# A change to a kernel

A Trainium2 kernel in raw Bass. Each change is traced through the code before it is run; then its result is given, and at the end why.

## The inputs

From the reference program:

~~~python
kernel_name = 'mk_adaln_d1_jaxref_r8_d071d9'
_drawn_inputs = setup_inputs
def setup_inputs(seed: int=0):
    np.random.seed(seed)
    _w = jnp.asarray
    def _L0_attn_setup():
        import jax, jax.numpy as jnp
        import numpy as np
        BLOCK_H = 32
        BLOCK_W = 32
        N_FEAT = 512
        K_FEAT = 512
        key = jax.random.key(seed)
        k1, k2, k3 = jax.random.split(key, 3)
        data = jax.random.normal(k1, (4, 128, K_FEAT), dtype=jnp.float32)
        weight = jax.random.normal(k2, (N_FEAT, K_FEAT), dtype=jnp.float32) * 0.02
        nb, kb = (N_FEAT // BLOCK_H, K_FEAT // BLOCK_W)
        block_pattern = jax.random.randint(k3, (nb, kb), 0, 2, dtype=jnp.int32)
        mask = jnp.repeat(jnp.repeat(block_pattern, BLOCK_H, axis=0), BLOCK_W, axis=1)
        return {'data': data, 'weight': weight, 'mask': mask}
    _L0_attn_in = _L0_attn_setup()
    def _L0_ffn_setup():
        import jax, jax.numpy as jnp
        import numpy as np
        HIDDEN = 512
        INTER = 1376
        SPARSITY = 0.5
        def _ternary_weight(key, out_dim, in_dim, sparsity):
            k_mask, k_sign = jax.random.split(key)
            nonzero = jax.random.bernoulli(k_mask, 1.0 - sparsity, (out_dim, in_dim))
            sign = jnp.where(jax.random.bernoulli(k_sign, 0.5, (out_dim, in_dim)), 1.0, -1.0)
            return (nonzero * sign).astype(jnp.float32)
        key = jax.random.key(seed)
        kx, kg, ku, kd, ksg, ksu, ksd = jax.random.split(key, 7)
        x = jax.random.normal(kx, (4, 256, HIDDEN), dtype=jnp.float32)
        Wg = _ternary_weight(kg, INTER, HIDDEN, SPARSITY)
        Wu = _ternary_weight(ku, INTER, HIDDEN, SPARSITY)
        Wd = _ternary_weight(kd, HIDDEN, INTER, SPARSITY)
        ag = jax.random.uniform(ksg, (INTER,), dtype=jnp.float32, minval=0.5, maxval=1.5) / np.sqrt(HIDDEN)
        au = jax.random.uniform(ksu, (INTER,), dtype=jnp.float32, minval=0.5, maxval=1.5) / np.sqrt(HIDDEN)
        ad = jax.random.uniform(ksd, (HIDDEN,), dtype=jnp.float32, minval=0.5, maxval=1.5) / np.sqrt(INTER)
        return {'x': x, 'Wg': Wg, 'Wu': Wu, 'Wd': Wd, 'ag': ag, 'au': au, 'ad': ad}
    _L0_ffn_in = _L0_ffn_setup()
    _L0_c = _w((lambda *s: np.random.randn(*s).astype(np.float32) * 0.05)(2, 512))
    _L0_wmod = _w((lambda *s: np.random.randn(*s).astype(np.float32) * 0.05)(512, 6 * 512) * 512 ** (-0.5))
    _d = {'L0_attn_data': _L0_attn_in['data'], 'L0_attn_weight': _L0_attn_in['weight'], 'L0_attn_mask': _L0_attn_in['mask'], 'L0_ffn_Wg': _L0_ffn_in['Wg'], 'L0_ffn_Wu': _L0_ffn_in['Wu'], 'L0_ffn_Wd': _L0_ffn_in['Wd'], 'L0_ffn_ag': _L0_ffn_in['ag'], 'L0_ffn_au': _L0_ffn_in['au'], 'L0_ffn_ad': _L0_ffn_in['ad'], 'L0_c': _L0_c, 'L0_wmod': _L0_wmod}
    _x0 = _d['L0_attn_data']
    _d['L0_attn_data'] = jax.random.normal(jax.random.fold_in(jax.random.key(seed), 1), (2, 512, 512), dtype=_x0.dtype)
    del _x0
    return _d
def setup_inputs(seed=0):
    import zlib
    import numpy as np
    out = dict(_drawn_inputs(seed))
    spreads = {}
    factors = {'L0_ffn_ag': 3.044, 'L0_ffn_au': 3.55, 'L0_ffn_ad': 3.581}
    for name, (base, spread) in spreads.items():
        noise = np.random.default_rng([zlib.crc32(name.encode()), seed]).standard_normal(out[name].shape)
        drawn = base * np.exp(spread * noise) if base else spread * noise
        out[name] = jnp.asarray(drawn.astype(out[name].dtype))
    for name, factor in factors.items():
        out[name] = (out[name] * factor).astype(out[name].dtype)
    return out
~~~

## The kernel

This version passes the check below. Parts that the changes do not touch are left out, as marked.

~~~python
from contextlib import ExitStack
import concourse.bass as bass
from concourse import mybir
F32 = mybir.dt.float32
F32R = mybir.dt.float32r
I32 = mybir.dt.int32
U16 = mybir.dt.uint16
U8 = mybir.dt.uint8
ALU = mybir.AluOpType
ACT = mybir.ActivationFunctionType
AX_X = mybir.AxisListType.X
P = 128
D = 512
KT = D // P
NB = 2
TT = 4
SEQ = TT * P
F = 1376
C = -(-F // P)
FT = F - (C - 1) * P
BLK = 32
NBLK = D // BLK
EPS = 1e-5
GATE_MIN = 0.25
STEPS = NB * C
WARM_UP = 18
BY_POOL = 6
H1_CHUNK = C + -NB * KT * SEQ // (3 * D)
LAG = 2
SHIFT = BLK + NB
CHECKS_AT = {0: 3, 2: 1, 3: 2}
GROUPS = [(0, 5), (5, C)]
GROUP_OF = [g for g, (a, b) in enumerate(GROUPS) for _ in range(a, b)]
def gu_bank(s, u):
    return 3 if (s, u) == (1, 1) else (2 * s + u + 2) % 3
def adaln_block(nc, x, att_w, att_mask, cond, mod_ln1, mod_ln2, mod_gate, w_gu, w_gu_tail, w_down,
                scales, scales_tail, down_scale, out):
    with ExitStack() as ctx:
        def sb(name, shape, dt=F32):
            return ctx.enter_context(nc.sbuf_tensor(name, shape, dt))
        def sem(name):
            return ctx.enter_context(nc.semaphore(name))
        xt = sb("xt", [P, NB * TT, D])
        xn = sb("xn", [P, TT, D])
        ht = sb("ht", [P, NB, KT, 2, SEQ], F32R)
        hbuf = sb("hbuf", [P, 2, SEQ])
# ... lines 47 to 54 left out
        junk = sb("junk", [P, 3 * D], U8)
        scal = sb("scal", [P, C, 2])
        adc = sb("adc", [P, KT])
        gcol = sb("gcol", [P, 2, KT, NB])
# ... lines 59 to 61 left out
        ident = sb("ident", [P, P])
# ... lines 63 to 68 left out
        modc = sb("modc", [P, 2, KT, 4])
        bns = sb("bns", [P, 2 * NB, TT, 6])
        mv = sb("mv", [P, 2 * NB, TT, 2])
        veps = sb("veps", [P, 2 * NB, TT])
        rstd = sb("rstd", [P, 2 * NB, TT])
        mhalf = sb("mhalf", [P, TT])
# ... lines 75 to 78 left out
        h1 = wffn[:, H1_CHUNK:C, :].rearrange("p c n -> p (c n)")[:, 0:NB * KT * SEQ]\
# ... lines 80 to 82 left out
        def raw_gu(c, u, k):
            return wffn[:, c, (u * KT + k) * P:(u * KT + k + 1) * P]
        def raw_d(c):
            return wffn[:, c, 2 * D:3 * D]
        def whi_d(s):
            return whi_dn[:, s % 3, :]
        bank = [ctx.enter_context(nc.psum_tensor(f"bank{i}", [P, D], F32)) for i in range(8)]
        d_cond = sem("d_cond")
        d_x = [sem(f"d_x{t}") for t in range(NB * TT)]
# ... lines 92 to 96 left out
        d_ffn = [sem(f"d_ffn{c}") for c in range(C)]
        d_small = sem("d_small")
        d_out = sem("d_out")
        zeroed = sem("zeroed")
        tail_zero = sem("tail_zero")
        ident_z = sem("ident_z")
# ... lines 103 to 108 left out
        cols_ok = sem("cols_ok")
        modc_ok = sem("modc_ok")
        gate_s = sem("gate_s")
        gate_a = sem("gate_a")
        gate_m = sem("gate_m")
        gcol_ok = sem("gcol_ok")
        gate_done = sem("gate_done")
        gate_ok = sem("gate_ok")
        msum_ok = sem("msum_ok")
        blk_done = sem("blk_done")
        keep_ok = sem("keep_ok")
        masked = sem("masked")
        bn_done = sem("bn_done")
        stats_ok = sem("stats_ok")
        veps_ok = sem("veps_ok")
        rstd_ok = sem("rstd_ok")
        xn_ok = sem("xn_ok")
        xt_done = sem("xt_done")
        h_ok = sem("h_ok")
        h_hi = sem("h_hi")
        h_lo = sem("h_lo")
        att_done = sem("att_done")
        att_read = sem("att_read")
        x1_ok = sem("x1_ok")
        checked = sem("checked")
        flagv_ok = sem("flagv_ok")
        flag_done = sem("flag_done")
        flag_ok = sem("flag_ok")
        wgu_hi = sem("wgu_hi")
        wd_hi = sem("wd_hi")
        gate_mm = sem("gate_mm")
# ... lines 140 to 142 left out
        in_hi = sem("in_hi")
        in_lo = sem("in_lo")
        down_mm = sem("down_mm")
        acc_mm = sem("acc_mm")
        acc_read = sem("acc_read")
        out_ok = sem("out_ok")
        out_last = sem("out_last")
        def wait_down(eng, s):
            if s % C == C - 1:
                eng.wait_ge(acc_mm, TT * (s // C + 1))
            else:
                eng.wait_ge(down_mm, s - s // C + 1)
        block = ctx.enter_context(nc.Block())
        @block.sync
        def _(sp):
            for t in range(TT):
                sp.dma_start(xt[:, t, :], x[t * P:(t + 1) * P, :]).then_inc(d_x[t], 16)
            def load_att(k):
                sp.dma_start(maskt[:, k, :], att_mask[k * P:(k + 1) * P, :]).then_inc(d_mask[k], 16)
                sp.dma_start(modw[:, k // 2, 2 * (k % 2):2 * (k % 2) + 2, :], mod_ln1[k])\
                  .then_inc(d_ln1[k], 16)
                sp.dma_start(awork[:, k, :], att_w[k * P:(k + 1) * P, :]).then_inc(d_att[k], 16)
            def load_x(t):
                sp.dma_start(xt[:, t, :], x[t * P:(t + 1) * P, :]).then_inc(d_x[t], 16)
            for k in range(KT):
                load_att(k)
            for t in range(TT, NB * TT):
                load_x(t)
            sp.dma_start(modw[:, 2, :, :], mod_gate[0]).then_inc(d_gate[0], 16)
            sp.wait_ge(rows_done, 2)
            sp.dma_start(modw[:, 0, :, :], mod_ln2[0]).then_inc(d_ln2[0], 16)
            for c in range(C):
                if c == H1_CHUNK:
                    sp.wait_ge(att_done, NB * TT)
                if c == 1:
                    sp.wait_ge(rows_done, 4)
                    sp.dma_start(modw[:, 1, :, :], mod_ln2[1]).then_inc(d_ln2[1], 16)
                if c < C - 1:
                    sp.dma_start(wffn[:, c, 0:2 * D], w_gu[c]).then_inc(d_ffn[c], 16)
                    sp.dma_start(raw_d(c), w_down[c * P:(c + 1) * P, :]).then_inc(d_ffn[c], 16)
                else:
                    sp.wait_ge(tail_zero, 1)
                    sp.dma_start(wffn[:, c, 0:2 * D].rearrange("p (n i) -> p n i", i=P)[:, :, 0:FT],
                                 w_gu_tail).then_inc(d_ffn[c], 16)
                    sp.dma_start(wffn[0:FT, c, 2 * D:3 * D], w_down[c * P:F, :])\
                      .then_inc(d_ffn[c], 16)
                if c == 4:
                    sp.wait_ge(rows_done, KT + 1)
                    sp.dma_start(modw[:, 2, :, :], mod_gate[1]).then_inc(d_gate[1], 16)
            for n in range(BY_POOL):
                sp.wait_ge(out_ok, n + 1)
                sp.dma_start(out[n * P:(n + 1) * P, :], xt[:, n, :]).then_inc(d_out, 16)
            sp.wait_ge(d_out, 16 * NB * TT)
        @block.gpsimd
        def _(pool):
            pool.memset(ident[:, :], 0.0).then_inc(ident_z, 1)
            pool.memset(mhalf[:, :], -0.5).then_inc(ident_z, 1)
            pool.wait_ge(ident_z, 2)
            pool.affine_select(out=ident[:, :], in_=ident[:, :], compare_op=ALU.not_equal, fill=1.0,
                               base=0, pattern=[[-1, P]], channel_multiplier=1).then_inc(ident_ok, 1)
            def inverse_deviation(q, half):
                two = slice(2 * half, 2 * half + 2)
                pool.wait_ge(stats_ok, TT * q + 2 * half + 2)
                pool.tensor_scalar(veps[:, q, two], mv[:, q, two, 1], EPS, None, ALU.add)\
                    .then_inc(veps_ok, 1)
                pool.wait_ge(veps_ok, 2 * q + half + 1)
                pool.tensor_tensor(rstd[:, q, two], veps[:, q, two], mhalf[:, 0:2], ALU.pow)\
                    .then_inc(rstd_ok, 1)
            def mask_weights(k):
                pool.wait_ge(d_att[k], 16)
                pool.wait_ge(keep_ok, k + 1)
                w = awork[:, k, :].rearrange("p (b i) -> p b i", i=BLK)
                pool.tensor_tensor(w, w, keep[:, k, :].unsqueeze(2).to_broadcast([P, NBLK, BLK]),
                                   ALU.mult).then_inc(masked, 1)
            def add_to_x(b, t):
                n = b * TT + t
                pool.wait_ge(att_read, n + 1)
                pool.tensor_tensor(xt[:, n, :], xt[:, n, :], xn[:, t, :], ALU.add).then_inc(x1_ok, 1)
            inverse_deviation(0, 0)
            inverse_deviation(0, 1)
            for k in range(KT):
                mask_weights(k)
            inverse_deviation(1, 0)
            inverse_deviation(1, 1)
            for b in range(NB):
                for t in range(TT):
                    add_to_x(b, t)
                inverse_deviation(2 + b, 0)
                inverse_deviation(2 + b, 1)
                if b == 0:
                    pool.wait_ge(att_done, NB * TT)
                    pool.memset(wffn[:, C - 1, :], 0.0).then_inc(tail_zero, 1)
            for n in range(BY_POOL):
                pool.wait_ge(acc_read, n + 1)
                pool.tensor_tensor(xt[:, n, :], xt[:, n, :], xn[:, n % TT, :], ALU.add)\
                    .then_inc(out_ok, 1)
        @block.scalar
        def _(act):
            act.dma_start(condt[:, :, :], cond).then_inc(d_cond, 16)
            act.dma_start(scal[:, 0:C - 1, :], scales).then_inc(d_small, 16)
            act.dma_start(adc[:, :], down_scale).then_inc(d_small, 16)
            act.wait_ge(zeroed, 2)
            act.dma_start(scal[0:FT, C - 1, :], scales_tail).then_inc(d_small, 16)
            act.wait_ge(d_cond, 16)
            act.wait_ge(zeroed, 3)
            act.activation(sc[:, :, :].rearrange("p j (i m) -> p j i m", m=SHIFT)[:, :, :, 0:NB],
                           condt[:, :, :].unsqueeze(2).to_broadcast([P, KT, KT, NB]), ACT.Silu)\
               .then_inc(silu_c, 1)
            ROWS_BANK = [6, 6, 6, 6, 6, 2, 2, 3]
            ROWS_SLOT = [0, 1, 0, 1, 2, 0, 1, 2]
            ROWS_LAST = {2: 0, 3: 1, 5: 2, 6: 3, 7: 4}
            def copy_rows(n):
                act.wait_ge(rows_done, n + 1)
                if n in ROWS_LAST:
                    act.wait_ge(cols_done, ROWS_LAST[n] + 1)
                act.activation(rows[:, ROWS_SLOT[n], :], bank[ROWS_BANK[n]][:, 0:P], ACT.Copy)\
                   .then_inc(rows_copied, 1)
            def copy_gate(n, src):
                act.wait_ge(gate_done, n + 1)
                act.wait_ge(msum_ok, KT)
                act.activation(gates[:, n, :], src[:, :], ACT.Copy).then_inc(gate_ok, 1)
            def modulate(n):
                q, k = divmod(n, KT)
                layer, b = divmod(q, NB)
                act.wait_ge(xt_done, n + 1)
                act.wait_ge(modc_ok, k + 1 if layer == 0 else KT + 1 + k // 2)
                if q < 2:
                    dst = h1[:, b, k, :]
                else:
                    dst = hbuf[:, n % 2, :]
                    if n >= 10:
                        act.wait_ge(h_lo, n - 9)
                src = bank[4 + n % 2] if q < 2 else bank[n % 2] if q == 2 else bank[3]
                act.activation(dst, src[:, :], ACT.Identity,
                               bias=modc[:, layer, k, 2 + b:3 + b],
                               scale=modc[:, layer, k, b:b + 1]).then_inc(h_ok, 1)
            def check_chunk(c):
                act.wait_ge(d_ffn[c], 32)
                if c == C - 1:
                    act.wait_ge(tail_zero, 1)
                if c:
                    act.wait_ge(checked, c)
                low = wffn[:, c, :].bitcast(U16).rearrange("p (n h) -> p n h", h=2)[:, :, 0]
                act.activation(junk[:, :], low, ACT.Copy, accum_out=chk[:, c:c + 1])\
                   .then_inc(checked, 1)
            def round_gu(s):
                act.wait_ge(d_ffn[s % C], 32)
                if s >= 2:
                    act.wait_ge(up_mm, s - 1)
                act.activation(whi_gu[:, s % 2, :], wffn[:, s % C, 0:2 * D], ACT.Copy)\
                   .then_inc(wgu_hi, 1)
            def round_d(s):
                if s >= 3:
                    wait_down(act, s - 3)
                act.activation(whi_d(s), raw_d(s % C), ACT.Copy).then_inc(wd_hi, 1)
            for k in range(KT):
                copy_rows(k)
                modulate(k)
            check_at = iter(range(C))
            copy_rows(4)
            modulate(4)
            modulate(5)
            copy_gate(0, bank[6])
            modulate(6)
            modulate(7)
            copy_gate(1, bank[7])
            check_chunk(next(check_at))
            copy_rows(5)
            check_chunk(next(check_at))
            copy_rows(6)
            for _ in range(3):
                check_chunk(next(check_at))
            round_gu(0)
            for n in range(8, 12):
                modulate(n)
            for s in range(STEPS):
                if s + 1 < STEPS:
# ... lines 320 to 324 left out
                if s == 0:
                    act.wait_ge(d_small, 48)
                if s >= 2:
                    act.wait_ge(inner_ok, s - 1)
                act.activation(silu_g[:, s % 2, :], bank[gu_bank(s, 0)][:, :], ACT.Silu,
                               scale=scal[:, s % C, 0:1]).then_inc(silu_ok, 1)
                round_d(s)
                if s > 0:
# ... lines 333 to 342 left out
            for n in range(BY_POOL, NB * TT):
                act.wait_ge(out_last, n - BY_POOL + 1)
                act.dma_start(out[n * P:(n + 1) * P, :], xt[:, n, :]).then_inc(d_out, 16)
        @block.vector
        def _(dve):
            dve.memset(blkones[:, :], 0.0).then_inc(zeroed, 1)
            dve.memset(scal[:, C - 1, :], 0.0).then_inc(zeroed, 1)
            dve.memset(sc[:, :, :], 0.0).then_inc(zeroed, 1)
            dve.memset(oneplus[:, :], 0.0).then_inc(zeroed, 1)
            dve.wait_ge(zeroed, 4)
            for g in range(P // BLK):
                s = slice(g * BLK, (g + 1) * BLK)
                dve.memset(blkones[s, s], 1.0).then_inc(consts_ok, 1)
            dve.memset(onecol[:, :], 1.0).then_inc(consts_ok, 1)
            ones = oneplus[:, :].rearrange("p (g v b) -> p g v b", g=2, v=2)[:, :, 0, :]
            dve.memset(ones, 1.0).then_inc(consts_ok, 1)
            def stats(q, t):
                n = q * TT + t
                if q < 2:
                    dve.wait_ge(d_x[n], 16)
                else:
                    dve.wait_ge(x1_ok, n - NB * TT + 1)
                dve.bn_stats(bns[:, q, t, :], xt[:, n % (NB * TT), :]).then_inc(bn_done, 1)
                dve.wait_ge(bn_done, n + 1)
                dve.bn_aggr(mv[:, q, t, :], bns[:, q, t, :]).then_inc(stats_ok, 1)
            def normalise(q, tiles=range(TT)):
                if q:
                    dve.wait_ge(xt_done, TT * q)
                if q >= 2:
                    dve.wait_ge(x1_ok, TT * (q - 1))
                for t in tiles:
                    if t % 2 == 0:
                        dve.wait_ge(rstd_ok, 2 * q + t // 2 + 1)
                        dve.wait_ge(stats_ok, TT * q + t + 2)
                    dve.tensor_scalar(xn[:, t, :], xt[:, q % NB * TT + t, :], mv[:, q, t, 0:1],
                                      rstd[:, q, t:t + 1], ALU.subtract, ALU.mult).then_inc(xn_ok, 1)
            def sum_mask(k):
                dve.wait_ge(d_mask[k], 16)
                dve.tensor_reduce(msum[:, k, :], maskt[:, k, :].rearrange("p (b i) -> p b i", i=BLK),
                                  AX_X, ALU.add).then_inc(msum_ok, 1)
            def keep_blocks(k):
                dve.wait_ge(blk_done, k + 1)
                dve.tensor_scalar(keep[:, k, :], bank[7][:, 0:NBLK], 0.0, None, ALU.is_gt)\
                   .then_inc(keep_ok, 1)
            def sum_columns(use, count, src):
                dve.wait_ge(cols_done, use + 1)
                part = src[:, 0:P].rearrange("p (j r) -> p r j", r=BLK)[:, 0:count * NB, :]
                dve.tensor_reduce(colv[:, use, 0:count, :].rearrange("p i b -> p (i b)"), part, AX_X, ALU.add)\
                   .then_inc(cols_ok, 1)
                dve.wait_ge(cols_ok, use + 1)
            def mod_columns(n):
                use = n if n < KT else n + 1
                count = 2 if n < KT else KT
                sum_columns(use, count, bank[7 if n < KT else 7 - n])
                dve.wait_ge(consts_ok, 6)
                dst = modc[:, 0, n, :] if n < KT else \
                    modc[:, 1, 2 * (n - KT):2 * (n - KT) + 2, :].rearrange("p k v -> p (k v)")
                dve.tensor_tensor(dst, colv[:, use, 0:count, :].rearrange("p i b -> p (i b)"),
                                  oneplus[:, 0:count * NB], ALU.add).then_inc(modc_ok, 1)
            def split(n):
                b, k = divmod(n - NB * KT, KT)
                i = n - NB * KT + 1
                dve.wait_ge(h_ok, n + 1)
                dve.tensor_copy(ht[:, b, k, 0, :], hbuf[:, n % 2, :]).then_inc(h_hi, 1)
                dve.wait_ge(h_hi, i)
                dve.tensor_tensor(ht[:, b, k, 1, :], hbuf[:, n % 2, :],
                                  ht[:, b, k, 0, :].bitcast(F32), ALU.subtract).then_inc(h_lo, 1)
            def guard_gate(layer, src):
                use = KT if layer == 0 else 2 * KT - 1
                sum_columns(use, KT, src)
                g = colv[:, use, :, :]
                half_sign, gate = gscr[:, layer, :, :], gcol[:, layer, :, :]
                dve.tensor_scalar(half_sign, g, 0.0, 0.5, ALU.is_ge, ALU.subtract)\
                   .then_inc(gate_s, 1)
                dve.wait_ge(gate_s, layer + 1)
                dve.scalar_tensor_tensor(gate, half_sign, 2.0, g, ALU.mult, ALU.mult)\
                   .then_inc(gate_a, 1)
                dve.wait_ge(gate_a, layer + 1)
                dve.scalar_tensor_tensor(gate, gate, GATE_MIN, half_sign, ALU.max, ALU.mult)\
                   .then_inc(gate_m, 1)
                if layer == 1:
                    dve.wait_ge(gate_m, 2)
                    dve.wait_ge(d_small, 48)
                    dve.tensor_tensor(gate, gate, adc[:, :].unsqueeze(2).to_broadcast([P, KT, NB]),
                                      ALU.mult).then_inc(gcol_ok, 1)
            def gate_linear(b, t):
                n = b * TT + t
                dve.wait_ge(att_done, n + 1)
                dve.wait_ge(gate_ok, b + 1)
                dve.wait_ge(xt_done, TT * NB + TT * b)
                if b:
                    dve.wait_ge(x1_ok, TT)
                dve.scalar_tensor_tensor(xn[:, t, :], bank[4 * b + t][:, :], 2.0, gates[:, b, :],
                                         ALU.mult, ALU.mult).then_inc(att_read, 1)
            def flag_vector(g):
                a, z = GROUPS[g]
                dve.wait_ge(checked, z)
                dve.tensor_reduce(flagv[:, g:g + 1], chk[:, a:z], AX_X, ALU.max)\
                   .then_inc(flagv_ok, 1)
            def read_flag(g):
                dve.wait_ge(flag_done, g + 1)
                dve.tensor_scalar(flags[0:1, g:g + 1], bank[3][0:1, 0:1], 0.0, None, ALU.is_gt)\
                   .then_inc(flag_ok, 1)
            def ffn_inner(s):
                c = s % C
                if s == 0:
                    dve.wait_ge(d_small, 48)
                dve.wait_ge(up_mm, s + 1)
                dve.wait_ge(silu_ok, s + 1)
                if s >= 2:
                    dve.wait_ge(in_lo, s - 1)
                dve.scalar_tensor_tensor(inner[:, s % 2, :], bank[gu_bank(s, 1)][:, :],
                                         scal[:, c, 1:2], silu_g[:, s % 2, :],
                                         ALU.mult, ALU.mult).then_inc(inner_ok, 1)
                dve.wait_ge(inner_ok, s + 1)
# ... lines 458 to 461 left out
                dve.wait_ge(in_hi, s + 1)
                dve.tensor_tensor(lo, inner[:, s % 2, :], hi.bitcast(F32), ALU.subtract)\
                   .then_inc(in_lo, 1)
            def gate_ffn(b, t):
                n = b * TT + t
                dve.wait_ge(acc_mm, n + 1)
                dve.wait_ge(gate_ok, NB + b + 1)
                dve.wait_ge(xt_done, 4 * TT)
                if b:
                    dve.wait_ge(out_ok, TT)
                dve.scalar_tensor_tensor(xn[:, t, :], bank[4 + t][:, :], 2.0, gates[:, 2 + b, :],
                                         ALU.mult, ALU.mult).then_inc(acc_read, 1)
            for t in range(TT):
                stats(0, t)
            normalise(0, (0, 1))
            sum_mask(0)
            normalise(0, (2, 3))
            keep_blocks(0)
            mod_columns(0)
            sum_mask(1)
            keep_blocks(1)
            mod_columns(1)
            sum_mask(2)
            keep_blocks(2)
            sum_mask(3)
            mod_columns(2)
            keep_blocks(3)
            stats(1, 0)
            stats(1, 1)
            mod_columns(3)
            stats(1, 2)
            stats(1, 3)
            normalise(1)
            guard_gate(0, bank[7])
            for t in range(TT):
                gate_linear(0, t)
            for t in range(TT):
                stats(2, t)
            mod_columns(4)
            normalise(2)
            mod_columns(5)
            flag_vector(0)
            read_flag(0)
            for n in range(8, 12):
                split(n)
            for s in range(STEPS):
# ... lines 508 to 514 left out
                if s == 0:
                    stats(3, 0)
                    stats(3, 1)
                if s == 1:
                    stats(3, 2)
                    stats(3, 3)
                if s == 2:
                    normalise(3)
                if s == 3:
                    guard_gate(1, bank[3])
# ... lines 525 to 537 left out
        def _(pe):
            def mod_rows(n, count, src, dst):
                if n == 0:
                    pe.wait_ge(silu_c, 1)
                for i in range(count):
                    for j in range(KT):
                        last = pe.matmul(dst[BLK * j:BLK * (j + 1), 0:P], sc[:, j, i * BLK:(i + 1) * BLK],
                                         src(j)[:, i * P:(i + 1) * P], start=(i == 0), stop=(i == count - 1))
                last.then_inc(rows_done, 1)
            def rows_ln1(k):
                pe.wait_ge(d_ln1[k], 16)
                if k:
                    pe.wait_ge(rows_copied, k)
                m = modw[:, k // 2, 2 * (k % 2):2 * (k % 2) + 2, :].rearrange("p a n -> p (a n)")
                mod_rows(k, 2, lambda j: m[:, j * (D // 2):(j + 1) * (D // 2)], bank[6])
            def columns(slot, dst):
                pe.transpose(dst[:, 0:P], rows[:, slot, :], ident[:, :]).then_inc(cols_done, 1)
            def columns_ln1(k):
                pe.wait_ge(rows_copied, k + 1)
                pe.wait_ge(keep_ok, k + 1)
                columns(k % 2, bank[7])
            def mask_blocks(k):
                pe.wait_ge(msum_ok, k + 1)
                pe.wait_ge(consts_ok, 6)
                if k:
                    pe.wait_ge(modc_ok, k)
                pe.matmul(bank[7][:, 0:NBLK], blkones[:, :], msum[:, k, :], start=True, stop=True)\
                  .then_inc(blk_done, 1)
            def transposes(n):
                q, k = divmod(n, KT)
                dst = bank[4 + n % 2] if q < 2 else bank[n % 2] if q == 2 else bank[3]
                if k == 0:
                    pe.wait_ge(xn_ok, TT * (q + 1))
                if q == 2 and k < 2:
                    pe.wait_ge(att_read, k + 1)
                elif q == 3:
                    pe.wait_ge(h_ok, n)
                elif n >= 2:
                    pe.wait_ge(h_ok, n - 1)
                for t in range(TT):
                    last = pe.transpose(dst[:, t * P:(t + 1) * P], xn[:, t, k * P:(k + 1) * P],
                                        ident[:, :])
                last.then_inc(xt_done, 1)
            def linear(b, k, t):
                if t == 0:
                    pe.wait_ge(h_ok, TT * b + k + 1)
                    if b == 0:
                        pe.wait_ge(masked, k + 1)
                if b == 1 and k == 0:
                    if t < 2:
                        pe.wait_ge(h_ok, 7 + t)
                    else:
                        pe.wait_ge(gate_ok, t - 1)
                last = pe.matmul(bank[4 * b + t][:, :], h1[:, b, k, t * P:(t + 1) * P],
                                 awork[:, k, :], start=(k == 0), stop=(k == KT - 1))
                if k == KT - 1:
                    last.then_inc(att_done, 1)
            def gate_all(layer, b, dst):
                for k in range(KT):
                    last = pe.transpose(dst[:, k * P:(k + 1) * P],
                                        gcol[:, layer, k, b:b + 1].to_broadcast([P, P]),
                                        ident[:, :])
                last.then_inc(gate_done, 1)
            def flag_sum(g):
                pe.wait_ge(flagv_ok, g + 1)
                pe.matmul(bank[3][0:1, 0:1], flagv[:, g:g + 1], onecol[:, :], start=True, stop=True)\
                  .then_inc(flag_done, 1)
            general = []
            def load_flag(g):
                pe.wait_ge(flag_ok, g + 1)
                general.append(pe.value_load(flags[0:1, g:g + 1], min_val=0, max_val=1))
            def gate_up_product(s, u, k, part, native):
                b, c = divmod(s, C)
                w = whi_gu[:, s % 2, (u * KT + k) * P:(u * KT + k + 1) * P]
                h = ht[:, b, k, part, :]
                if native:
                    w, h = raw_gu(c, u, k), h.bitcast(F32)
                return pe.matmul(bank[gu_bank(s, u)][:, :], w, h, start=(k == 0 and part == 0),
                                 stop=(k == KT - 1 and part == 1))
            def gate_up_first():
                pe.wait_ge(wgu_hi, 1)
                pe.wait_ge(modc_ok, KT + 2)
                pe.wait_ge(h_ok, 11)
                def products(native):
                    for k in range(KT):
                        for part in range(2):
                            pe.wait_ge(h_lo if part else h_hi, k + 1)
                            for u in range(2):
                                last = gate_up_product(0, u, k, part, native)
                                if k == KT - 1 and part == 1:
                                    last.then_inc(up_mm if u else gate_mm, 1)
                with pe.If(general[0]):
                    products(True)
                with pe.Else():
                    products(False)
            def gate_up(s):
                b, c = divmod(s, C)
                pe.wait_ge(wgu_hi, s + 1)
                def products(native):
                    for u, done in ((0, gate_mm), (1, up_mm)):
                        if u == 1 and s > 1:
                            pe.wait_ge(silu_ok, s)
                        for k in range(KT):
                            if c == 0 and u == 0:
                                pe.wait_ge(h_lo, TT * b + k + 1)
                            for part in range(2):
                                last = gate_up_product(s, u, k, part, native)
                        last.then_inc(done, 1)
                if s == 1:
                    pe.wait_ge(h_ok, 12)
                else:
                    pe.wait_ge(inner_ok, s - 1)
# ... lines 650 to 653 left out
            def down_product(s, t, native):
# ... lines 655 to 662 left out
                if c == C - 1:
                    last.then_inc(acc_mm, 1)
                elif t == TT - 1:
                    last.then_inc(down_mm, 1)
            def down(s):
                b, c = divmod(s, C)
# ... lines 669 to 681 left out
            def down_last():
# ... lines 683 to 685 left out
                def products(native):
                    for i, (s, t) in enumerate([(o, 0), (a, 0), (o, 1), (a, 1), (o, 2), (z, 0),
                                                (z, 1), (a, 2), (z, 2), (o, 3), (a, 3), (z, 3)]):
                        if i == 5:
                            pe.wait_ge(in_lo, z + 1)
                            pe.wait_ge(wd_hi, z + 1)
                        down_product(s, t, native)
                with pe.If(general[-1]):
                    products(True)
                with pe.Else():
                    products(False)
            def gate_rows():
                pe.wait_ge(d_gate[0], 16)
                pe.wait_ge(rows_copied, KT)
                mod_rows(4, KT, lambda j: modw[:, 2, j, :], bank[6])
            def gate_columns():
                pe.wait_ge(rows_copied, KT + 1)
                pe.wait_ge(modc_ok, KT)
                columns(2, bank[7])
            def gate_first(b):
                pe.wait_ge(gate_m, 1)
                gate_all(0, b, bank[6 + b])
            pe.wait_ge(ident_ok, 1)
            for _ in range(WARM_UP):
                pe.matmul(bank[0][:, 0:P], ident[:, :], ident[:, :], start=True, stop=True)
            rows_ln1(0)
            mask_blocks(0)
            columns_ln1(0)
            transposes(0)
            transposes(1)
            mask_blocks(1)
            rows_ln1(1)
            between = {
                (0, 0): [lambda: columns_ln1(1)],
                (0, 2): [lambda: mask_blocks(2), lambda: transposes(2)],
                (0, 3): [lambda: rows_ln1(2)],
                (1, 0): [lambda: columns_ln1(2)],
                (1, 1): [lambda: mask_blocks(3), lambda: rows_ln1(3)],
                (1, 2): [lambda: transposes(3)],
                (1, 3): [lambda: columns_ln1(3)],
                (2, 3): [gate_rows],
                (3, 0): [lambda: transposes(4), gate_columns],
                (3, 1): [lambda: transposes(5)],
                (3, 2): [lambda: gate_first(0), lambda: transposes(6)],
                (3, 3): [lambda: transposes(7), lambda: gate_first(1)],
            }
            for k in range(KT):
                for t in range(TT):
                    linear(0, k, t)
                    for more in between.get((k, t), []):
                        more()
            for k in range(KT):
                for t in range(TT):
                    linear(1, k, t)
                    if (k, t) == (0, 3):
                        pe.wait_ge(d_ln2[0], 16)
                        pe.wait_ge(att_read, 3)
                        mod_rows(5, KT, lambda j: modw[:, 0, j, :], bank[2])
                    if (k, t) == (1, 1):
                        pe.wait_ge(rows_copied, 6)
                        pe.wait_ge(att_read, 4)
                        columns(0, bank[3])
                        pe.wait_ge(d_ln2[1], 16)
                        mod_rows(6, KT, lambda j: modw[:, 1, j, :], bank[2])
                    if (k, t) == (1, 3):
                        pe.wait_ge(rows_copied, 7)
# ... lines 752 to 755 left out
                    if (k, t) == (2, 3):
                        pe.wait_ge(modc_ok, KT + 1)
                        flag_sum(0)
                    if (k, t) == (3, 0):
# ... lines 760 to 763 left out
            for s in range(STEPS):
# ... lines 765 to 784 left out
                if s == 10:
                    pe.wait_ge(h_ok, 4 * TT)
                    gate_all(1, 0, bank[3])
                if s == 11:
# ... lines 789 to 791 left out
def kernel(L0_attn_data, L0_attn_weight, L0_attn_mask, L0_ffn_Wg, L0_ffn_Wu, L0_ffn_Wd, L0_ffn_ag,
# ... lines 793 to 796 left out
    def c_(a):
        return np.ascontiguousarray(a)
# ... lines 799 to 801 left out
    wmod = np.asarray(L0_wmod).reshape(KT, P, 6, D)
    def ln_weights(scale, shift):
        w = wmod[:, :, [scale, shift], :].reshape(KT, P, 2, KT, P)
        return w.transpose(3, 1, 0, 2, 4)
# ... lines 806 to 826 left out
    args = [nc.dram_tensor(f"in_{name}", a.shape, mybir.dt.from_np(a.dtype), kind="ExternalInput").ap()
            for name, a in arrays.items()]
    args.append(nc.dram_tensor("out_0", (NB * SEQ, D), F32, kind="ExternalOutput").ap())
# ... lines 830 to 833 left out
~~~

## The check

Each version is built for the chip and then run in the instruction-level simulator with its race detector on. The run must end, and the outputs must be finite and agree with the reference within bounds. A version can fail by a data race, a semaphore race, a deadlock, NaN or inf, wrong values, a read of memory that it has not written, or a refusal by the build. The simulator fills memory that was never written with NaN and refuses most reads of bytes that still belong to an earlier tile. The race detector takes semaphore waits and drains, with what follows from them, as order. Queue order serves between TensorE's matmuls and transposes, except in the row-tile case below; on another engine it does not order a compute instruction's write after an earlier compute instruction's read, whatever the distance. It also counts as data races, when nothing orders them, two engines on one PSUM bank and 32-partition quadrant, reads included; two matmuls from different row tiles of one tiling mode into one bank and quadrant; and two Pool instructions in which different Q7 cores both read or both write the same 16 partitions, the cores being counted from each operand's start partition. A wait on an engine's compute instruction covers its earlier compute instructions. Most reads of SBUF or PSUM bytes last written under another tensor's name are refused, padding included.

## Change 1, to the kernel above

~~~diff
--- before.py
+++ after.py
@@ -23,7 +23,8 @@
 EPS = 1e-5
 GATE_MIN = 0.25
 STEPS = NB * C
-WARM_UP = 18
+WARM_UP = 14
+FIRST = 2
 BY_POOL = 6
 H1_CHUNK = C + -NB * KT * SEQ // (3 * D)
 LAG = 2
@@ -123,7 +124,9 @@
         veps_ok = sem("veps_ok")
         rstd_ok = sem("rstd_ok")
         xn_ok = sem("xn_ok")
+        xt_first = sem("xt_first")
         xt_done = sem("xt_done")
+        h_first = sem("h_first")
         h_ok = sem("h_ok")
         h_hi = sem("h_hi")
         h_lo = sem("h_lo")
@@ -152,11 +155,13 @@
                 eng.wait_ge(acc_mm, TT * (s // C + 1))
             else:
                 eng.wait_ge(down_mm, s - s // C + 1)
+        def deviations(q, t):
+            if q == 0:
+                return 1 if t < 2 else t
+            return 3 + 2 * (q - 1) + t // 2 + 1
         block = ctx.enter_context(nc.Block())
         @block.sync
         def _(sp):
-            for t in range(TT):
-                sp.dma_start(xt[:, t, :], x[t * P:(t + 1) * P, :]).then_inc(d_x[t], 16)
             def load_att(k):
                 sp.dma_start(maskt[:, k, :], att_mask[k * P:(k + 1) * P, :]).then_inc(d_mask[k], 16)
                 sp.dma_start(modw[:, k // 2, 2 * (k % 2):2 * (k % 2) + 2, :], mod_ln1[k])\
@@ -164,11 +169,20 @@
                 sp.dma_start(awork[:, k, :], att_w[k * P:(k + 1) * P, :]).then_inc(d_att[k], 16)
             def load_x(t):
                 sp.dma_start(xt[:, t, :], x[t * P:(t + 1) * P, :]).then_inc(d_x[t], 16)
-            for k in range(KT):
+            for t in range(FIRST):
+                load_x(t)
+            load_att(0)
+            for t in range(FIRST, TT):
+                load_x(t)
+            for k in range(1, KT):
                 load_att(k)
             for t in range(TT, NB * TT):
                 load_x(t)
             sp.dma_start(modw[:, 2, :, :], mod_gate[0]).then_inc(d_gate[0], 16)
+            sp.dma_start(scal[:, 0:C - 1, :], scales).then_inc(d_small, 16)
+            sp.dma_start(adc[:, :], down_scale).then_inc(d_small, 16)
+            sp.wait_ge(zeroed, 2)
+            sp.dma_start(scal[0:FT, C - 1, :], scales_tail).then_inc(d_small, 16)
             sp.wait_ge(rows_done, 2)
             sp.dma_start(modw[:, 0, :, :], mod_ln2[0]).then_inc(d_ln2[0], 16)
             for c in range(C):
@@ -200,13 +214,13 @@
             pool.wait_ge(ident_z, 2)
             pool.affine_select(out=ident[:, :], in_=ident[:, :], compare_op=ALU.not_equal, fill=1.0,
                                base=0, pattern=[[-1, P]], channel_multiplier=1).then_inc(ident_ok, 1)
-            def inverse_deviation(q, half):
-                two = slice(2 * half, 2 * half + 2)
-                pool.wait_ge(stats_ok, TT * q + 2 * half + 2)
-                pool.tensor_scalar(veps[:, q, two], mv[:, q, two, 1], EPS, None, ALU.add)\
+            def inverse_deviation(q, a, z):
+                tiles = slice(a, z)
+                pool.wait_ge(stats_ok, TT * q + z)
+                pool.tensor_scalar(veps[:, q, tiles], mv[:, q, tiles, 1], EPS, None, ALU.add)\
                     .then_inc(veps_ok, 1)
-                pool.wait_ge(veps_ok, 2 * q + half + 1)
-                pool.tensor_tensor(rstd[:, q, two], veps[:, q, two], mhalf[:, 0:2], ALU.pow)\
+                pool.wait_ge(veps_ok, deviations(q, z - 1))
+                pool.tensor_tensor(rstd[:, q, tiles], veps[:, q, tiles], mhalf[:, 0:z - a], ALU.pow)\
                     .then_inc(rstd_ok, 1)
             def mask_weights(k):
                 pool.wait_ge(d_att[k], 16)
@@ -218,17 +232,19 @@
                 n = b * TT + t
                 pool.wait_ge(att_read, n + 1)
                 pool.tensor_tensor(xt[:, n, :], xt[:, n, :], xn[:, t, :], ALU.add).then_inc(x1_ok, 1)
-            inverse_deviation(0, 0)
-            inverse_deviation(0, 1)
-            for k in range(KT):
+            inverse_deviation(0, 0, 2)
+            mask_weights(0)
+            inverse_deviation(0, 2, 3)
+            inverse_deviation(0, 3, 4)
+            for k in range(1, KT):
                 mask_weights(k)
-            inverse_deviation(1, 0)
-            inverse_deviation(1, 1)
+            inverse_deviation(1, 0, 2)
+            inverse_deviation(1, 2, 4)
             for b in range(NB):
                 for t in range(TT):
                     add_to_x(b, t)
-                inverse_deviation(2 + b, 0)
-                inverse_deviation(2 + b, 1)
+                inverse_deviation(2 + b, 0, 2)
+                inverse_deviation(2 + b, 2, 4)
                 if b == 0:
                     pool.wait_ge(att_done, NB * TT)
                     pool.memset(wffn[:, C - 1, :], 0.0).then_inc(tail_zero, 1)
@@ -239,10 +255,6 @@
         @block.scalar
         def _(act):
             act.dma_start(condt[:, :, :], cond).then_inc(d_cond, 16)
-            act.dma_start(scal[:, 0:C - 1, :], scales).then_inc(d_small, 16)
-            act.dma_start(adc[:, :], down_scale).then_inc(d_small, 16)
-            act.wait_ge(zeroed, 2)
-            act.dma_start(scal[0:FT, C - 1, :], scales_tail).then_inc(d_small, 16)
             act.wait_ge(d_cond, 16)
             act.wait_ge(zeroed, 3)
             act.activation(sc[:, :, :].rearrange("p j (i m) -> p j i m", m=SHIFT)[:, :, :, 0:NB],
@@ -295,7 +307,19 @@
                 if s >= 3:
                     wait_down(act, s - 3)
                 act.activation(whi_d(s), raw_d(s % C), ACT.Copy).then_inc(wd_hi, 1)
-            for k in range(KT):
+            def modulate_first(a, z, transposed, count, done):
+                act.wait_ge(transposed, count)
+                act.wait_ge(modc_ok, 1)
+                cols = slice(a * P, z * P)
+                act.activation(h1[:, 0, 0, cols], bank[4][:, cols], ACT.Identity,
+                               bias=modc[:, 0, 0, 2:3], scale=modc[:, 0, 0, 0:1]).then_inc(done, 1)
+            copy_rows(0)
+            modulate_first(0, 2, xt_first, 1, h_first)
+            modulate_first(2, 3, xt_first, 2, h_first)
+            copy_rows(1)
+            modulate_first(3, 4, xt_done, 1, h_ok)
+            modulate(1)
+            for k in range(2, KT):
                 copy_rows(k)
                 modulate(k)
             check_at = iter(range(C))
@@ -371,9 +395,8 @@
                 if q >= 2:
                     dve.wait_ge(x1_ok, TT * (q - 1))
                 for t in tiles:
-                    if t % 2 == 0:
-                        dve.wait_ge(rstd_ok, 2 * q + t // 2 + 1)
-                        dve.wait_ge(stats_ok, TT * q + t + 2)
+                    dve.wait_ge(rstd_ok, deviations(q, t))
+                    dve.wait_ge(stats_ok, TT * q + t + 1)
                     dve.tensor_scalar(xn[:, t, :], xt[:, q % NB * TT + t, :], mv[:, q, t, 0:1],
                                       rstd[:, q, t:t + 1], ALU.subtract, ALU.mult).then_inc(xn_ok, 1)
             def sum_mask(k):
@@ -471,26 +494,27 @@
                     dve.wait_ge(out_ok, TT)
                 dve.scalar_tensor_tensor(xn[:, t, :], bank[4 + t][:, :], 2.0, gates[:, 2 + b, :],
                                          ALU.mult, ALU.mult).then_inc(acc_read, 1)
-            for t in range(TT):
-                stats(0, t)
+            stats(0, 0)
+            stats(0, 1)
+            sum_mask(0)
             normalise(0, (0, 1))
-            sum_mask(0)
-            normalise(0, (2, 3))
             keep_blocks(0)
             mod_columns(0)
+            stats(0, 2)
+            stats(0, 3)
+            normalise(0, (2, 3))
             sum_mask(1)
             keep_blocks(1)
             mod_columns(1)
             sum_mask(2)
+            sum_mask(3)
             keep_blocks(2)
-            sum_mask(3)
             mod_columns(2)
+            stats(1, 0)
             keep_blocks(3)
-            stats(1, 0)
-            stats(1, 1)
+            for t in range(1, TT):
+                stats(1, t)
             mod_columns(3)
-            stats(1, 2)
-            stats(1, 3)
             normalise(1)
             guard_gate(0, bank[7])
             for t in range(TT):
@@ -563,6 +587,13 @@
                     pe.wait_ge(modc_ok, k)
                 pe.matmul(bank[7][:, 0:NBLK], blkones[:, :], msum[:, k, :], start=True, stop=True)\
                   .then_inc(blk_done, 1)
+            def transposes_first(k, tiles, done=None):
+                pe.wait_ge(xn_ok, tiles[-1] + 1)
+                for t in tiles:
+                    last = pe.transpose(bank[4 + k][:, t * P:(t + 1) * P], xn[:, t, k * P:(k + 1) * P],
+                                        ident[:, :])
+                if done is not None:
+                    last.then_inc(done, 1)
             def transposes(n):
                 q, k = divmod(n, KT)
                 dst = bank[4 + n % 2] if q < 2 else bank[n % 2] if q == 2 else bank[3]
@@ -579,10 +610,12 @@
                                         ident[:, :])
                 last.then_inc(xt_done, 1)
             def linear(b, k, t):
-                if t == 0:
+                if (b, k) == (0, 0) and t < 3:
+                    pe.wait_ge(h_first, 1 if t < 2 else 2)
+                elif t == 0 or (b, k) == (0, 0):
                     pe.wait_ge(h_ok, TT * b + k + 1)
-                    if b == 0:
-                        pe.wait_ge(masked, k + 1)
+                if b == 0 and t == 0:
+                    pe.wait_ge(masked, k + 1)
                 if b == 1 and k == 0:
                     if t < 2:
                         pe.wait_ge(h_ok, 7 + t)
@@ -708,26 +741,26 @@
             pe.wait_ge(ident_ok, 1)
             for _ in range(WARM_UP):
                 pe.matmul(bank[0][:, 0:P], ident[:, :], ident[:, :], start=True, stop=True)
+            mask_blocks(0)
             rows_ln1(0)
-            mask_blocks(0)
+            transposes_first(0, (0, 1), xt_first)
+            transposes_first(1, (0, 1))
             columns_ln1(0)
-            transposes(0)
-            transposes(1)
-            mask_blocks(1)
-            rows_ln1(1)
             between = {
-                (0, 0): [lambda: columns_ln1(1)],
-                (0, 2): [lambda: mask_blocks(2), lambda: transposes(2)],
-                (0, 3): [lambda: rows_ln1(2)],
-                (1, 0): [lambda: columns_ln1(2)],
-                (1, 1): [lambda: mask_blocks(3), lambda: rows_ln1(3)],
-                (1, 2): [lambda: transposes(3)],
-                (1, 3): [lambda: columns_ln1(3)],
-                (2, 3): [gate_rows],
-                (3, 0): [lambda: transposes(4), gate_columns],
+                (0, 1): [lambda: transposes_first(0, (2,), xt_first), lambda: rows_ln1(1),
+                         lambda: transposes_first(0, (3,), xt_done)],
+                (0, 2): [lambda: mask_blocks(1), lambda: transposes_first(1, (2, 3), xt_done),
+                         lambda: columns_ln1(1)],
+                (1, 0): [lambda: transposes(2), lambda: rows_ln1(2)],
+                (1, 1): [lambda: mask_blocks(2)],
+                (1, 2): [lambda: columns_ln1(2)],
+                (1, 3): [lambda: mask_blocks(3), lambda: rows_ln1(3)],
+                (2, 0): [lambda: transposes(3)],
+                (2, 1): [lambda: columns_ln1(3)],
+                (3, 0): [lambda: transposes(4), gate_rows],
                 (3, 1): [lambda: transposes(5)],
-                (3, 2): [lambda: gate_first(0), lambda: transposes(6)],
-                (3, 3): [lambda: transposes(7), lambda: gate_first(1)],
+                (3, 2): [gate_columns, lambda: transposes(6)],
+                (3, 3): [lambda: gate_first(0), lambda: transposes(7), lambda: gate_first(1)],
             }
             for k in range(KT):
                 for t in range(TT):
~~~

### Trace

1. The diff, in order.
 - `WARM_UP` goes from 18 to 14, and `FIRST = 2` is new.
 - Semaphores `xt_first` and `h_first` are new, as is the helper `deviations`.
 - SP loads x tiles 0 and 1, `load_att(0)`, x tiles 2 and 3, then the other attention loads. It also takes over the three `d_small` DMAs from ACT.
 - Pool: `inverse_deviation(q, a, z)` runs in ranges 0-2, 2-3, 3-4 for q = 0 (`veps`, `rstd`), with `mask_weights(0)` moved earlier.
 - ACT: `modulate_first` reads column parts of bank 4 into `h1[:, 0, 0, :]`.
 - DVE: `normalise` waits per tile; stats, mask sums and normalise are reordered.
 - PE: `transposes_first` (banks 4 and 5), new waits in `linear`, `mask_blocks(0)` ahead of `rows_ln1(0)`, and a new `between` table.

2. Deviation counts. `deviations(0, t)` gives 1, 1, 2, 3. For q = 1 it gives 4, 4, 5, 5; for q = 2, 6 and 7; for q = 3, 8 and 9. Pool issues 3 + 2 + 2 + 2 = 9 increments of `veps_ok` and of `rstd_ok`. The range (0, 2, 3) waits `stats_ok` 3, then `veps_ok` `deviations(0, 2)` = 2. The range (1, 2, 4) waits `stats_ok` 8 and `veps_ok` 5. All values match their own writes. `mhalf[:, 0:z - a]` has width 1 or 2 of 4, and its memset is covered by `ident_z` 2.

3. Moved DMAs. SP issues `scales` and `down_scale`, waits `zeroed` 2 and then writes the tail of `scal`. The second DVE memset is the one on `scal[:, C - 1, :]`, so its zeros precede the DMA. Readers wait for `d_small` 48, the full total of three DMAs. DVE supplies `zeroed` with no earlier wait, so SP is not held for ever.

4. DVE and the first PE instructions. `normalise(0, (0, 1))` brings `xn_ok` to 2. `mask_blocks(0)` needs `msum_ok` 1 and `consts_ok` 6; DVE gives both early. `rows_ln1(0)` gives `rows_done` 1. `transposes_first(0, (0, 1), xt_first)` waits `xn_ok` 2, writes bank 4 columns 0:256 and brings `xt_first` to 1. `transposes_first(1, (0, 1))` writes bank 5 columns 0:256. `columns_ln1(0)` waits `rows_copied` 1 and `keep_ok` 1. DVE then reads bank 7 in `mod_columns(0)` and gives `modc_ok` 1.

5. Does the second write to bank 4 meet ACT's first read? ACT runs `modulate_first(0, 2, xt_first, 1, h_first)`, reading `bank[4][:, 0:256]`. PE's `linear(0, 0, 0)` waits `h_first` 1 before it goes on, and the transpose of tile 2 comes after `linear(0, 0, 1)`. That pair is ordered by `pe.wait_ge(h_first, 1 if t < 2 else 2)`.

6. Does the third write to bank 4 meet ACT's second read? The entry for (0, 1) runs three things in a row: `transposes_first(0, (2,), xt_first)`, `rows_ln1(1)`, `transposes_first(0, (3,), xt_done)`. After the first, `xt_first` is 2 and ACT may run `modulate_first(2, 3, xt_first, 2, h_first)`, which reads bank 4 columns 256:384 on all 128 partitions. PE next waits `d_ln1[1]` 16 and `rows_copied` 1, then writes bank 6, then waits `xn_ok` 4 and writes bank 4 columns 384:512 on all 128 partitions. The wait for `h_first` 2 stands in `linear(0, 0, 2)`, which comes after these callbacks.

7. Could one of those waits order the pair indirectly?
 - `rows_copied` 1 comes from `copy_rows(0)`, which ACT issues before both `modulate_first` calls. `copy_rows(1)`, the next increment, comes after the read but is not waited for here.
 - `xn_ok` 4 comes from DVE's tile 3 normalise. Its waits are `rstd_ok` 3 and `stats_ok` 4. DVE's earlier waits are `d_x`, `msum`-side DMAs, `blk_done` 1 and `cols_done` 1; the last rests on `rows_copied` 1.
 - `rstd_ok` 3 comes from Pool, which waited `d_att[0]`, `keep_ok` 1 and `stats_ok`. None depends on `h_first` 2.
 - `d_ln1[1]` comes from SP, which has by then waited on nothing of ACT's.
 In the other direction, the ACT read waits only for `xt_first` 2 and `modc_ok` 1, not for `xt_done` 1. The two accesses are unordered.

8. Do disjoint columns save it? The Trainium skill's PSUM page states that TensorE writing and ScalarE reading one bank and 32-partition quadrant collide even at different addresses. Columns 256:384 and 384:512 lie in the same 2 KiB bank 4, in all four quadrants. The check counts this as a data race.

9. Bank 5 and later bank 4. `transposes_first(1, (2, 3), xt_done)` writes bank 5 before ACT's `modulate(1)`, which waits `xt_done` 2, so those are ordered. `transposes(2)` waits `h_ok` 1, which is ACT's last part of bank 4, so the reuse is closed.

10. Banks 6 and 7. `rows_ln1(1)` waits `rows_copied` 1 before overwriting bank 6. `mask_blocks(1)` waits `modc_ok` 1, after DVE's bank 7 read, and `columns_ln1(1)` waits `keep_ok` 2. `gate_rows` at (3, 0) waits `rows_copied` 4, and `gate_first(0)` waits `gate_m` 1, which follows `cols_done` 5 and so `rows_copied` 5.

11. Does a deadlock arrive first? ACT's `copy_rows(1)` needs `rows_done` 2, given in the (0, 1) entry. `modulate_first(3, 4)` needs `xt_done` 1, from the same entry. `modulate(1)` needs `modc_ok` 2, hence `cols_done` 2 from (0, 2), where PE needed only `h_first` 2 and `rows_copied` 2. DVE's `keep_blocks(3)` needs `blk_done` 4 from (1, 3), which needs `modc_ok` 3, hence `cols_done` 3 from `columns_ln1(2)` at (1, 2). `mod_columns(3)` gets `cols_done` 4 at (2, 1), after `rows_copied` 4. `copy_rows(4)` gets `rows_done` 5 at (3, 0). The printed start has no cycle. `h1` reads of tiles 0 to 3 are matched by `h_first` 1, 1, 2 and `h_ok` 1.

12. Weighing. Counts, moved DMAs and the wait chain hold. The one fault is on bank 4: ACT's read of tile 2's columns against PE's transpose of tile 3, with no semaphore path either way. It occurs in the first phase, before any left-out line matters. Data at disjoint columns would stay finite in value terms, so the forecast is a PSUM bank conflict reported as a data race.

Verdict before the run: it fails with a data race (chance of passing: 4 in 100).

### Result

The version failed with a data race.

~~~text
PsumBankConflict: PSUM bank conflict (core 0): PE WRITE(bank4) and the earlier Activation READ(bank4) both use PSUM bank 4, partitions 0-31, and nothing orders them: the earlier instruction is Activation instruction #5 and engine PE is only synchronized with Activation instructions through #4.
Prior Instruction I-219 : ACT Activation wait:S[modc_ok]>=1 out=[dt.float32@wffn_set+12544:[[16896, 128], [1, 128]]] in=[dt.float32@bank4_set+256:[[512, 128], [1, 128]], dt.float32@modc_set+2:[[32, 128], [1, 1]], dt.float32@modc_set:[[32, 128], [1, 1]], 0] func=ActivationFunctionType.Identity  update:S[h_first]++1
Current Instruction I-1074 :  PE Matmult wait:S[xn_ok]>=4 out=[dt.float32@bank4_set+384:[[512, 128], [1, 128]]] in=[dt.float32@ident_set:[[128, 128], [1, 128]], dt.float32@xn_set+1536:[[2048, 128], [1, 128]]] start_tensor_calc=True stop_tensor_calc=True is_transpose=True tile_size=(128, 128) tile_position=(0, 0)  update:S[xt_done]++1
~~~

## Trying a fix

Steps 6 to 8 found this fault: I-219 is `modulate_first(2, 3, xt_first, 2, h_first)`, and I-1074 is the transpose of tile 3, which waits only for `xn_ok` 4. The repair tried here supplies `h_first` 2 before that write, after `rows_ln1(1)`.

~~~diff
--- before.py
+++ after.py
@@ -749,4 +749,5 @@
             between = {
                 (0, 1): [lambda: transposes_first(0, (2,), xt_first), lambda: rows_ln1(1),
+                         lambda: pe.wait_ge(h_first, 2),
                          lambda: transposes_first(0, (3,), xt_done)],
                 (0, 2): [lambda: mask_blocks(1), lambda: transposes_first(1, (2, 3), xt_done),
~~~

`h_first` 2 comes from ACT's read of columns 256:384, so PE's write of columns 384:512 now follows it. No cycle arises: that read needs `xt_first` 2 and `modc_ok` 1, both supplied without the third write, and ACT issues it before `copy_rows(1)`. No count changes. The other printed reuses of banks 4 to 7 have their waits. What remains is a hidden fault in later, partly omitted code, which looks unlikely. Chance of passing: 92 in 100.

The patched version passed the check.

The patched version passed the check, with step 11's finding of no cycle intact. It was not run on a chip. The added wait cures the fault: PE holds the tile 3 transpose until ACT's read of tile 2's columns is done, giving up the possible overlap of those two. It orders no more than that write needs, leaves the wait for `h_first` 2 in `linear(0, 0, 2)` redundant but harmless, and keeps the rest of the change. The wait need not stand after `rows_ln1(1)`, as the opening of the try has it: placed before it, after the tile 2 transpose, it would order the write too, since nothing that ACT needs for that read comes from `rows_ln1(1)`.

## Why change 1 failed

The Trainium skill's PSUM page gives the rule: two engines that use one bank and quadrant at the same time collide, even at disjoint columns.

The earlier kernel needed no such wait inside the fill: PE transposed all four tiles before `xt_done` 1 released ACT's read.

By that page, an overlap on a chip raises `PSUM_COLLISION` and mostly gives the reader wrong data. Whether these two overlap in time on a chip is not run.

The trace in hindsight. Steps 6 to 8 decided it, and their findings hold. Step 7's list of DVE's earlier waits leaves out waits on DVE's own semaphores and `rstd_ok` 1 and 2, which Pool gives without `h_first` 2, so the pair is unordered all the same.

Step 11 is false in "where PE needed only `h_first` 2 and `rows_copied` 2". Up to `columns_ln1(1)`, the `(0, 2)` trip also waits for `msum_ok` 2, `consts_ok` 6 and `modc_ok` 1 in `mask_blocks(1)`, then for `xn_ok` 4 and `keep_ok` 2. DVE can supply all of these from what is already issued, so the finding of no cycle in the printed start stands, and the patched version ran to its end.

The first result settles that no indirect chain through `rows_copied`, `xn_ok` or `d_ln1` orders the pair. No step that decided the case rested on left-out lines.

To carry over. When a one-shot PSUM fill is split into column parts that another engine reads as they land, check that each later write to that bank is ordered after every earlier read by that engine in the same 32-partition quadrants, disjoint columns included. Check that a wait which gives this order, directly or through other waits, stands before the write in the writing engine's order.
